# A change to a kernel

A Trainium2 kernel in raw Bass. Each change is traced through the code before it is run; then its result is given, and at the end why.

## The inputs

From the reference program:

~~~python
kernel_name = 'mk_seq_postln_d1_jaxref_r8_15bff9'
_drawn_inputs = setup_inputs
def setup_inputs(seed: int=0):
    np.random.seed(seed)
    _w = jnp.asarray
    def _L0_attn_setup():
        import jax, jax.numpy as jnp
        import numpy as np
        B, S, E, H = (2, 256, 128, 16)
        D = E // H
        key = jax.random.key(seed)
        k1, k2, k3 = jax.random.split(key, 3)
        x = jax.random.normal(k1, (B, S, E), dtype=jnp.float32)
        lim_qkv = np.sqrt(6.0 / (E + 3 * E)).astype(np.float32)
        lim_out = np.sqrt(6.0 / (E + E)).astype(np.float32)
        w_qkv = jax.random.uniform(k2, (E, 3 * E), jnp.float32, -lim_qkv, lim_qkv)
        w_out = jax.random.uniform(k3, (E, E), jnp.float32, -lim_out, lim_out)
        return {'x': x, 'w_qkv': w_qkv, 'w_out': w_out}
    _L0_attn_in = _L0_attn_setup()
    def _L0_ffn_setup():
        import jax, jax.numpy as jnp
        import numpy as np
        B, S = (4, 256)
        D_MODEL, D_FF, N_EXPERTS, TOP_K = (128, 512, 8, 2)
        T = B * S
        CAPACITY_FACTOR, MIN_CAP = (1.25, 4)
        CAP = max(int(CAPACITY_FACTOR * (T * TOP_K / N_EXPERTS)), MIN_CAP)
        key = jax.random.key(seed)
        ks = jax.random.split(key, 6)
        def w(k, shape, fan):
            return jax.random.normal(k, shape, jnp.float32) * fan ** (-0.5)
        return {'x': jax.random.normal(ks[0], (B, S, D_MODEL), jnp.float32), 'Wr': w(ks[1], (D_MODEL, N_EXPERTS), D_MODEL), 'W1': w(ks[2], (N_EXPERTS, D_MODEL, D_FF), D_MODEL), 'b1': jnp.zeros((N_EXPERTS, D_FF), jnp.float32), 'W2': w(ks[3], (N_EXPERTS, D_FF, D_MODEL), D_FF), 'b2': jnp.zeros((N_EXPERTS, D_MODEL), jnp.float32), 'fw1': w(ks[4], (D_MODEL, D_FF), D_MODEL), 'fb1': jnp.zeros((D_FF,), jnp.float32), 'fw2': w(ks[5], (D_FF, D_MODEL), D_FF), 'fb2': jnp.zeros((D_MODEL,), jnp.float32)}
    _L0_ffn_in = _L0_ffn_setup()
    _d = {'L0_attn_x': _L0_attn_in['x'], 'L0_attn_w_qkv': _L0_attn_in['w_qkv'], 'L0_attn_w_out': _L0_attn_in['w_out'], 'L0_ffn_Wr': _L0_ffn_in['Wr'], 'L0_ffn_W1': _L0_ffn_in['W1'], 'L0_ffn_b1': _L0_ffn_in['b1'], 'L0_ffn_W2': _L0_ffn_in['W2'], 'L0_ffn_b2': _L0_ffn_in['b2'], 'L0_ffn_fw1': _L0_ffn_in['fw1'], 'L0_ffn_fb1': _L0_ffn_in['fb1'], 'L0_ffn_fw2': _L0_ffn_in['fw2'], 'L0_ffn_fb2': _L0_ffn_in['fb2']}
    _x0 = _d['L0_attn_x']
    _d['L0_attn_x'] = jax.random.normal(jax.random.fold_in(jax.random.key(seed), 1), (16, 512, 128), dtype=_x0.dtype)
    del _x0
    return _d
def setup_inputs(seed=0):
    import zlib
    import numpy as np
    out = dict(_drawn_inputs(seed))
    spreads = {'L0_ffn_b1': (0.0, 0.46),
     'L0_ffn_b2': (0.0, 0.316),
     'L0_ffn_fb1': (0.0, 0.1),
     'L0_ffn_fb2': (0.0, 0.1)}
    factors = {}
    for name, (base, spread) in spreads.items():
        noise = np.random.default_rng([zlib.crc32(name.encode()), seed]).standard_normal(out[name].shape)
        drawn = base * np.exp(spread * noise) if base else spread * noise
        out[name] = jnp.asarray(drawn.astype(out[name].dtype))
    for name, factor in factors.items():
        out[name] = (out[name] * factor).astype(out[name].dtype)
    return out
~~~

## The kernel

This version passes the check below. Parts that the changes do not touch are left out, as marked.

~~~python
from contextlib import ExitStack
import concourse.bass as bass
from concourse import mybir
F32 = mybir.dt.float32
BF16 = mybir.dt.bfloat16
U32 = mybir.dt.uint32
ALU = mybir.AluOpType
ACT = mybir.ActivationFunctionType
AX = mybir.AxisListType
P = 128
BATCH, S, E = 16, 512, 128
H = 16
D = E // H
ST = S // P
SCALE = 1.0 / float(D) ** 0.5
PARTS = 3
QK_ROWS = PARTS * PARTS * D
# ... lines 18 to 20 left out
HALF = H // 2
HP = PAIRS // 2
GROUP = 4
NG = H // GROUP
VW = 32
# ... lines 26 to 29 left out
SPARE_BANK = RING_BANKS - 1
# ... lines 31 to 33 left out
UNITS = NG * ST
# ... lines 35 to 38 left out
def attention(nc, ctx, block, x_dram, wqkv_dram, wout_dram, xT_dram, ident, ident_dram, z, moments, rstd, attn_last, w_r, early_loads, choice_rows, zero, x1T_sooner):
    def sb(name, shape, dt):
        return ctx.enter_context(nc.sbuf_tensor(name, shape, dt))
    def ps(name, shape):
        return ctx.enter_context(nc.psum_tensor(name, shape, F32))
    def sem(name):
        return ctx.enter_context(nc.semaphore(name))
    rows_dram = nc.dram_tensor("qk_rows", [2, 2, PARTS, PARTS, D, H, S], BF16, kind="Internal").ap()
    w_qkv = sb("w_qkv", [P, 3 * E], F32)
    w_out = sb("w_out", [P, E], F32)
    xT = [sb(f"xT{i}", [P, S], F32) for i in range(2)]
    part = [sb(f"part{i}", [P, PARTS, S], BF16) for i in range(2)]
    whole = [sb(f"whole{i}", [P, S], F32) for i in range(2)]
    rest_ = [sb(f"rest{i}", [P, S], F32) for i in range(2)]
    q_main = [sb(f"q_main{i}", [P, PAIRS, S], BF16) for i in range(2)]
    k_main = [sb(f"k_main{i}", [P, PAIRS, S], BF16) for i in range(2)]
    q_tail = [sb(f"q_tail{i}", [P, PAIRS, S], BF16) for i in range(2)]
    k_tail = [sb(f"k_tail{i}", [P, PAIRS, S], BF16) for i in range(2)]
    v_ones = [sb(f"v_ones{i}", [P, ST, H, VW], F32) for i in range(2)]
    neg_max = [sb(f"neg_max{i}", [P, 2, HP, ST], F32) for i in range(2)]
    max_part = [sb(f"max_part{i}", [HALF * ST, PARTS, P], BF16) for i in range(2)]
# ... lines 60 to 65 stand in the diff
    tile_moments = sb("tile_moments", [P, ST, 2], F32)
    eps_col = sb("eps_col", [P, ST, 2], F32)
    attn_out = sb("attn_out", [P, ST, E], F32)
    z_stage = sb("z_stage", [P, ST, E], F32)
    minus_half = sb("attn_minus_half", [P, ST], F32)
    outT = sb("outT", [P, S], F32)
    max_ps = ps("max_ps", [P, 3, S])
    ring_ps = ps("ring_ps", [P, RING_BANKS, S])
    pv_ps = ps("pv_ps", [P, S])
    load_qkv = sem("load_qkv")
    load_ident = sem("load_ident")
    load_out = sem("load_out")
    load_x = [sem("load_x0"), sem("load_x1")]
    load_z = [sem("load_z0"), sem("load_z1")]
    tails_set = sem("tails_set")
    v_zero_set = sem("v_zero_set")
# ... lines 82 to 88 left out
    misc_wr = sem("misc_wr")
    misc_rd = sem("misc_rd")
    part1_done = sem("part1_done")
    parts_done = sem("parts_done")
    rest_done = sem("rest_done")
    part2_done = sem("part2_done")
    parts_out = sem("parts_out")
    first_x = sem("first_x")
    first_in = sem("first_in")
    first_part1 = sem("first_part1")
    stack_in = [[sem(f"stack_in{c}{h}") for h in range(2)] for c in range(2)]
    mpart1 = sem("mpart1")
    mpart2 = sem("mpart2")
    mpart3 = sem("mpart3")
    mrow_in = [sem("mrow_in0"), sem("mrow_in1")]
    stats_done = sem("stats_done")
    aggr_done = sem("aggr_done")
    moments_kept = sem("moments_kept")
# ... lines 107 to 112 stand in the diff
    zero_set = sem("zero_set")
    choice_zeroed = sem("choice_zeroed")
    rstd_done = sem("rstd_done")
    first_normed = sem("first_normed")
# ... lines 117 to 129 stand in the diff
        if b < BATCH - 1:
            return b + 1, 1 - c, (u + LEAD - H) // 2, (u + LEAD - H) % 2 * 2
        return None
    def rows_of(parity):
        return slice(RG * parity, RG * parity + RG)
    def parity_of(slot):
        return FIRST if slot == 0 else 1 - FIRST
    RING = []
    for u in range(UNITS):
        n = GROUP * u
        task = [("misc", u)] if u in TASK else []
        late = TASK.get(u, "").startswith("max")
        RING += [("exp", n), ("exp", n + 1)] + ([] if late else task) + [("exp", n + 2), ("exp", n + 3)] + (task if late else [])
    exp_place = {i: p for p, (kind, i) in enumerate(RING) if kind == "exp"}
    task_place = {i: p for p, (kind, i) in enumerate(RING) if kind == "misc"}
    DEEP_FROM = len(RING) * (BATCH - 1) + exp_place[GROUP * DEEP_UNIT]
# ... lines 146 to 153 left out
    def task_bank(b, u):
        return bank_at(b, task_place[u])
    spare_bank = ring_ps[:, SPARE_BANK, :]
# ... lines 157 to 167 left out
    def has(task, b):
        if task in ("norm1", "outT", "proj"):
            return b > 0
        if task in ("q", "k"):
            return b < BATCH - 2
        if task in ("max0", "v"):
            return b < BATCH - 1
        return True
    def tasks_before(b, u):
        n = sum(1 for v in TASK if v < u and has(TASK[v], b))
        if b >= 1:
            late = 2 if b == BATCH - 1 else 0
            return PRO + PER_BATCH * b - 3 - late + n
        return PRO + n
    def batches(body):
        for b in range(BATCH):
            body(b, b % 2)
    end = tasks_before(BATCH - 1, UNITS)
    def parts_to_dram(eng, b, c, qk):
        eng.wait_ge(parts_done, 2 * b + qk + 1)
        by_copy = rows_dram[c, qk].rearrange("n m d h s -> m (d h) n s" if qk == 0 else "m n d h s -> m (d h) n s")
        for copy in range(PARTS):
            eng.dma_start(by_copy[copy], part[qk][:, :, :]).then_inc(parts_out, 16)
# ... lines 191 to 208 left out
    def stack_load(eng, b, c, half, qks):
        eng.wait_ge(parts_out, 32 * PARTS * (b + 1))
        for qk in qks:
            main, tail = ((q_main[c], q_tail[c]), (k_main[c], k_tail[c]))[qk]
            src = rows_dram[c, qk].rearrange("n m d h s -> (n m d) h s")
            for parity in range(2):
                hs = slice(half * HALF + parity * HP, half * HALF + (parity + 1) * HP)
# ... lines 216 to 220 left out
    def _(sp):
# ... lines 222 to 242 left out
        def body(b, c):
# ... lines 244 to 247 left out
            each = 2 * TILES // BATCH
            sp.dma_start(choice_rows[:, b * each:(b + 1) * each, :], zero[:, :].unsqueeze(1).to_broadcast([P, each, E])
# ... lines 250 to 254 left out
            if b < BATCH - 2:
                for qk in (0, 1):
                    parts_to_dram(sp, b + 2, c, qk)
            if b < BATCH - 1:
                rows(b + 1, 1 - c, 0)
            if b < BATCH - 2:
# ... lines 261 to 265 left out
        sp.wait_ge(choice_zeroed, 16 * BATCH)
        sp.wait_ge(early_in, 16 * len(early_loads))
        sp.wait_ge(load_z[1], 8 * BATCH)
    @block.gpsimd
    def _(pool):
# ... lines 271 to 276 left out
        for b in (0, 1):
            pool.wait_ge(v_zero_set, b + 1)
            for sub in range(2):
                last = nc.gpsimd.memset(by_half(b)[:, :, sub, :, sub * (D + 1) + D:sub * (D + 1) + D + 1], 1.0)
            last.then_inc(v_ones_set, 1)
# ... lines 282 to 284 left out
            pool.wait_ge(part2_done, 2 * b + qk + 1)
            nc.gpsimd.tensor_tensor(part[qk][:, 2, :], rest_[qk][:, :], part[qk][:, 1, :],
                                    ALU.subtract).then_inc(parts_done, 1)
        def split(b, qk):
            pool.wait_ge(misc_rd, tasks_before(b - 2, AT["q" if qk == 0 else "k"]) + 1)
            pool.wait_ge(parts_out, 32 * PARTS * b)
            pool.wait_ge(parts_done, 2 * (b - 1) + qk + 1)
            nc.gpsimd.tensor_copy(part[qk][:, 0, :], whole[qk][:, :]).then_inc(part1_done, 1)
            pool.wait_ge(part1_done, 2 * (b - 2) + qk + 1)
            rest(b, qk)
            pool.wait_ge(rest_done, 2 * b + qk + 1)
            nc.gpsimd.tensor_copy(part[qk][:, 1, :], rest_[qk][:, :]).then_inc(part2_done, 1)
            part3(b, qk)
        def root(b):
            ts = slice(b * ST, (b + 1) * ST)
            if b == 0:
# ... lines 301 to 306 stand in the diff
            if b >= 1:
                pool.wait_ge(stats_done, b)
            zb = z[:, b * ST:(b + 1) * ST, 0:E]
            nc.gpsimd.tensor_tensor(z_stage[:, :, :], zb, attn_out[:, :, :], ALU.add).then_inc(z_staged, 1)
            pool.wait_ge(z_staged, b + 1)
            nc.gpsimd.tensor_tensor(zb, zb, attn_out[:, :, :], ALU.add).then_inc(z_kept, 1)
        pool.wait_ge(parts_done, 2)
        for qk in (0, 1):
            pool.wait_ge(misc_rd, 3 + qk + 1)
            rest(1, qk)
        for qk in (0, 1):
            part3(1, qk)
        def body(b, c):
            if b < BATCH - 2:
# ... lines 321 to 330 stand in the diff
    @block.tensor
    def _(pe):
        def claim(b, place):
            kind, of, i = last_in_bank(b, place)
            if kind == "exp":
                pe.wait_ge(exp_done, TILES_B * of + i + 1)
            elif kind == "misc":
                pe.wait_ge(misc_rd, tasks_before(of, i) + 1)
            elif kind == "max":
                pe.wait_ge(max_done, TILES_B * BATCH)
            else:
                pe.wait_ge(misc_rd, PRO)
        def t_qk(b, c, bank, qk):
            if b == 0:
                pe.wait_ge(first_x, 16)
            else:
                pe.wait_ge(load_x[c], 8 * (b + c))
            nc.tensor.matmul(bank, w_qkv[:, qk * E:(qk + 1) * E], xT[c][:, :],
                             start=True, stop=True).then_inc(misc_wr, 1)
        def t_v(c, bank):
            for t in range(ST):
                last = nc.tensor.matmul(bank[:, t * P:(t + 1) * P], xT[c][:, t * P:(t + 1) * P],
                                        w_qkv[:, 2 * E:3 * E], start=True, stop=True)
            last.then_inc(misc_wr, 1)
        def t_max(b, half, bank):
            pe.wait_ge(max_done, 64 * b + 32 * half + 32)
            nc.tensor.transpose(bank[0:HALF * ST, 0:P], neg_max[half][:, :, :, :].rearrange("p a q t -> p (a q t)"),
                                ident[:, :]).then_inc(misc_wr, 1)
        def t_norm(b, half, bank):
            pe.wait_ge(raw_done, 2 * b + half + 1)
            for t in range(ST):
# ... lines 362 to 368 stand in the diff
            last.then_inc(misc_wr, 1)
        def t_proj(bank):
            for t in range(ST):
                last = nc.tensor.matmul(bank[:, t * P:(t + 1) * P], outT[:, t * P:(t + 1) * P], w_out[:, :],
                                        start=True, stop=True)
            last.then_inc(misc_wr, 1)
        def stacks_ready(b, c, half):
            pe.wait_ge(stack_in[c][half], 64 * (b - c) + 128)
        def score_max(b, c, pair, t, slot):
            n = 2 * (ST * pair + t) + slot
            if b > 0 or n >= BANKS:
                pe.wait_ge(max_done, TILES_B * b + before_bank(n))
            rows = rows_of(parity_of(slot))
            nc.tensor.matmul(max_ps[:, n % BANKS, :], q_main[c][rows, pair, t * P:(t + 1) * P],
                             k_main[c][rows, pair, :], start=True, stop=True).then_inc(scores_a, 1)
        def score_exp(b, c, u, j):
            g, t = u // ST, u % ST
            n = GROUP * u + j
# ... lines 387 to 389 left out
        def score_tail(b, c, u, j):
            g, t = u // ST, u % ST
            n = GROUP * u + j
# ... lines 393 to 396 left out
        def pv(b, v_slot, u):
            g, t = u // ST, u % ST
            pe.wait_ge(exp_done, TILES_B * b + GROUP * u + GROUP)
            if u % HALF == 0 and (b, u) != (0, 0):
                pe.wait_ge(raw_done, 2 * b + u // HALF)
            for j in range(GROUP):
                mm = nc.tensor.matmul(pv_ps[VW * j:VW * (j + 1), :], v_ones[v_slot][:, t, g * GROUP + j, :],
                                      probs[u % 2][:, j, :], start=(u % HALF == 0), stop=(u % HALF == HALF - 1))
            mm.then_inc(pv_done, 1)
        pe.wait_ge(load_qkv, 16)
        for b in (0, 1):
            for i, product in enumerate(("q", "k", "v")[:3 if b == 0 else 2]):
                n = 3 * b + i
                if n >= RING_BANKS:
                    pe.wait_ge(misc_rd, n - RING_BANKS + 1)
# ... lines 412 to 416 left out
        for m in range(LEAD):
            if m == 0:
                pe.wait_ge(first_in, 64)
            elif m == 2 * SOON:
                stacks_ready(0, 0, 0)
            elif m == 2 * HP:
                stacks_ready(0, 0, 1)
            for i in range(2):
                for slot in range(2):
                    score_max(0, 0, m // 2, m % 2 * 2 + i, slot)
                if m == 2 * HP and i == 0:
                    pe.wait_ge(misc_rd, PRO - 1)
                    t_max(0, 0, spare_bank)
# ... lines 430 to 435 left out
            if ahead is not None:
                score_max(*ahead[0:3], ahead[3] + i, 1)
            score_tail(b, c, u, 2 * i + 1)
        def side_task(b, c, u, task):
            claim(b, task_place[u])
            bank = task_bank(b, u)
            if task == "q":
                t_qk(b + 2, c, bank, 0)
            elif task == "k":
                t_qk(b + 2, c, bank, 1)
            elif task == "v":
                t_v(1 - c, bank)
            elif task == "max0":
                t_max(b + 1, 0, bank)
            elif task == "max1":
                t_max(b, 1, bank)
# ... lines 452 to 458 stand in the diff
                t_proj(bank)
            else:
                t_norm(b, 0, bank)
        def body(b, c):
            for u in range(UNITS):
                ahead = maxima_for(b, c, u)
                if ahead is not None and ahead[2] % HP == 0 and ahead[3] == 0:
                    stacks_ready(ahead[0], ahead[1], ahead[2] // HP)
                task = TASK.get(u)
                task = task if task is not None and has(task, b) else ""
                chunk(b, c, u, 0, ahead)
                if task and not task.startswith("max"):
                    side_task(b, c, u, task)
                chunk(b, c, u, 1, ahead)
                if task.startswith("max"):
                    side_task(b, c, u, task)
                if u > 0:
                    pv(b, c, u - 1)
                elif b > 0:
                    pv(b - 1, 1 - c, UNITS - 1)
        batches(body)
        pv(BATCH - 1, 1, UNITS - 1)
        def sooner_T(k):
            pe.wait_ge(first_normed, k + 1)
            if k >= SPARE_BANK:
                pe.wait_ge(sooner_rd, k - SPARE_BANK + 1)
            for t in range(ST):
                mm = nc.tensor.transpose(ring_ps[:, k % SPARE_BANK, t * P:(t + 1) * P], z[:, k * ST + t, 0:E], ident[:, :])
            mm.then_inc(sooner_wr, 1)
        pe.wait_ge(misc_rd, end)
        sooner_T(0)
# ... lines 490 to 496 stand in the diff
        sooner_T(3)
    @block.scalar
    def _(act):
        def exps(b, u, heads):
            if 0 in heads and 16 * b + u >= 2:
                act.wait_ge(pv_done, 16 * b + u - 1)
            for j in heads:
                n = GROUP * u + j
                act.wait_ge(scores_b, TILES_B * b + n + 1)
                nc.scalar.activation(probs[u % 2][:, j, :], exp_bank(b, n), ACT.Exp,
                                     scale=SCALE).then_inc(exp_done, 1)
        def e_part1(qk, count, bank):
            act.wait_ge(misc_wr, count + 1)
            nc.scalar.copy(part[qk][:, 0, :], bank)
        def e_whole(b, qk, count, bank):
            act.wait_ge(misc_wr, count + 1)
            if b >= 1:
                act.wait_ge(rest_done, 2 * (b - 1) + qk + 1)
            nc.scalar.copy(whole[qk][:, :], bank).then_inc(misc_rd, 1)
        def e_part2(b, qk):
            act.wait_ge(rest_done, 2 * b + qk + 1)
            nc.scalar.copy(part[qk][:, 1, :], rest_[qk][:, :]).then_inc(part2_done, 1)
        def e_v(c, count, bank):
            act.wait_ge(misc_wr, count + 1)
            split = bank.rearrange("p (a s j d) -> p a s j d", s=2, j=GROUP, d=D)
            for sub in range(2):
                last = nc.scalar.copy(by_half(c)[:, :, sub, :, sub * (D + 1):sub * (D + 1) + D], split[:, :, sub, :, :])
            last.then_inc(misc_rd, 1)
        def e_max(b, half, count, bank):
            act.wait_ge(misc_wr, count + 1)
# ... lines 527 to 532 stand in the diff
        def e_z(b, count, bank):
            act.wait_ge(misc_wr, count + 1)
            if b >= 1:
                act.wait_ge(z_kept, b)
            nc.scalar.copy(attn_out[:, :, :], bank.rearrange("p (t e) -> p t e", t=ST)).then_inc(misc_rd, 1)
        def e_raw(b, half, count):
            act.wait_ge(pv_done, UNITS * b + HALF * half + HALF)
            act.wait_ge(misc_wr, count)
            nc.scalar.copy(out_raw[half][:, :], pv_ps[:, :]).then_inc(raw_done, 1)
        act.dma_start(w_qkv[:, :], wqkv_dram).then_inc(load_qkv, 16)
        for qk in (0, 1):
            act.wait_ge(misc_wr, qk + 1)
            nc.scalar.copy(part[qk][:, 0, :], first_bank(qk)).then_inc(first_part1, 1)
        parts_to_dram(act, 0, 0, 1)
        act.wait_ge(v_ones_set, 2)
        act.wait_ge(misc_rd, 2)
        e_v(0, 2, first_bank(2))
        first_load(act, 1)
        act.wait_ge(parts_out, 32 * PARTS)
        for qk in (0, 1):
            e_part1(qk, 3 + qk, first_bank(3 + qk))
            e_whole(1, qk, 3 + qk, first_bank(3 + qk))
        e_part2(1, 0)
        e_part2(1, 1)
        e_max(0, 0, PRO - 1, spare_bank)
        def side_copy(b, c, u, task):
            count, bank = tasks_before(b, u), task_bank(b, u)
            if task == "q":
                e_whole(b + 2, 0, count, bank)
            elif task == "k":
                e_whole(b + 2, 1, count, bank)
            elif task == "v":
                e_v(1 - c, count, bank)
            elif task == "max0":
# ... lines 567 to 572 stand in the diff
                e_z(b - 1, count, bank)
        def body(b, c):
            for u in range(UNITS):
                task = TASK.get(u)
                task = task if task is not None and has(task, b) else ""
                exps(b, u, (0, 1))
                if task and not task.startswith("max"):
                    side_copy(b, c, u, task)
                exps(b, u, (2, 3))
                if task.startswith("max"):
                    side_copy(b, c, u, task)
                if u == HALF:
                    e_raw(b, 0, tasks_before(b, 0))
                elif u == 0 and b > 0:
                    e_raw(b - 1, 1, tasks_before(b, 0))
        batches(body)
        e_raw(BATCH - 1, 1, end)
        act.wait_ge(sooner_wr, 2)
        nc.scalar.copy(x1T_sooner[:, 1, :], ring_ps[:, 1, :])
        e_outT(end + 1, spare_bank)
        act.wait_ge(misc_wr, end + 3)
        nc.scalar.copy(attn_last[:, :, :], spare_bank.rearrange("p (t e) -> p t e", t=ST))
    @block.vector
    def _(dve):
        def maximum(b, pair, t, slot):
            n = 2 * (ST * pair + t) + slot
            dve.wait_ge(scores_a, TILES_B * b + n + 1)
            if pair % HP == 0 and t == 0 and slot == 0 and b >= 1:
                dve.wait_ge(mpart1, 2 * b - 1 + pair // HP)
            nc.vector.tensor_reduce(neg_max[pair // HP][:, parity_of(slot), pair % HP, t:t + 1], max_ps[:, n % BANKS, :],
                                    AX.X, ALU.max, negate=True).then_inc(max_done, 1)
        def max_rest1(b, half, bank):
            n = 2 * b + half
            dve.wait_ge(mpart1, n + 1)
            nc.vector.tensor_tensor(max_rest[half][:, 0, :], bank[0:HALF * ST, 0:P], max_part[half][:, 0, :], ALU.subtract
                                    ).then_inc(misc_rd, 1)
        def max_part2(b, half, count):
            dve.wait_ge(misc_rd, count + 1)
            nc.vector.tensor_copy(max_part[half][:, 1, :], max_rest[half][:, 0, :]).then_inc(mpart2, 1)
        def max_part3(b, half):
# ... lines 613 to 631 stand in the diff
            last = nc.vector.bn_stats(tile_stats[:, t, :], z_stage[:, t, :])
            if t == ST - 1:
                last.then_inc(stats_done, 1)
        def aggregate(t):
            last = nc.vector.bn_aggr(tile_moments[:, t, :], tile_stats[:, t, :])
            if t == ST - 1:
                last.then_inc(aggr_done, 1)
        def first_norm(b):
            dve.wait_ge(rstd_done, b + 1)
            dve.wait_ge(z_kept, b + 1)
            for t in range(b * ST, (b + 1) * ST):
                last = nc.vector.tensor_scalar(z[:, t, 0:E], z[:, t, 0:E], moments[:, t, 0:1], rstd[:, t:t + 1],
                                               ALU.subtract, ALU.mult)
            last.then_inc(first_normed, 1)
        def keep_sooner(k):
            dve.wait_ge(sooner_wr, k + 1)
# ... lines 648 to 655 left out
        def first_split(qk):
# ... lines 657 to 659 left out
            dve.sem_inc(misc_rd, 1)
# ... lines 661 to 670 left out
        for m in range(LEAD):
            for n in range(4):
                maximum(0, m // 2, m % 2 * 2 + n // 2, n % 2)
                if m == 2 * HP and n == 2:
                    max_rest1(0, 0, spare_bank)
                elif m == 2 * HP and n == 3:
                    max_part2(0, 0, PRO - 1)
            if m == 2 * HP:
                max_part3(0, 0)
        def body(b, c):
            for u in range(UNITS):
                count = tasks_before(b, u)
                task, before = TASK.get(u), TASK.get(u - 1)
                task = task if task is not None and has(task, b) else ""
                before = before if before is not None and has(before, b) else ""
                done = b > 0
                if u == AGGREGATE and done:
                    dve.wait_ge(stats_done, b)
                ahead = maxima_for(b, c, u)
# ... lines 690 to 702 stand in the diff
                            max_part2(mb, half, tasks_before(b, u - 1))
                        else:
                            max_part3(mb, half)
                    if u == STATS and done:
                        stats(b - 1, t)
                    if u == AGGREGATE and done:
                        aggregate(t)
                if u == AGGREGATE and done:
                    keep_moments(b - 1)
                if b == BATCH - 1 and u >= DRAIN:
                    first_norm(u - DRAIN)
                    if u >= UNITS - (DRAIN - 2):
                        first_norm(u - 2)
                if task == "max0":
                    max_rest1(b + 1, 0, task_bank(b, u))
                elif task == "max1":
# ... lines 719 to 726 stand in the diff
TILES = BATCH * S // P
CHUNKS = BATCH
WAYS = 4
GROUPS = CHUNKS // WAYS
TOK = BATCH * S
FF, EXP, CAP = 512, 8, 320
FC = FF // P
ET = -(-CAP // P)
SLOT_TILES = EXP * CAP // P
def pieces_of(e):
    pieces, slot = [], e * CAP
    while slot < (e + 1) * CAP:
        rows = min(P - slot % P, (e + 1) * CAP - slot)
        pieces.append((slot // P, slot % P, rows, slot - e * CAP))
        slot += rows
# ... lines 742 to 764 left out
def feed_forward(nc, ctx, block, w, ident, z, moments, rstd, attn_last, w_r, fw1, fb1, sum_rows, out_dram, x1T_sooner, constants):
    def sb(name, shape, dt=F32):
        return ctx.enter_context(nc.sbuf_tensor(name, shape, dt))
    def ps(name, shape):
        return ctx.enter_context(nc.psum_tensor(name, shape, F32))
    def sem(name):
        return ctx.enter_context(nc.semaphore(name))
# ... lines 772 to 784 left out
    x1T_rest = sb("x1T_rest", [P, CHUNKS - SOONER, S])
    hidden = [sb(f"hidden{i}", [P, FC, S]) for i in range(2)]
# ... lines 787 to 795 left out
    before = [sb(f"before{i}", [P, TILES], BF16) for i in range(2)]
# ... lines 797 to 804 left out
    logitT = sb("logitT", [P, S])
# ... lines 806 to 819 left out
    tr_ps = ps("tr_ps", [P, S])
    logit_ps = ps("logit_ps", [P, S])
    h_ps = ps("h_ps", [P, FC, S])
    y_ps = ps("y_ps", [P, S])
    rank_ps = ps("rank_ps", [P, S])
# ... lines 825 to 887 left out
    def _(sp):
        for dst, src in ((fw2[:, :, :], w["fw2"].rearrange("(c p) n -> p c n", p=P)),
                         (fb2[:, :], w["fb2"].rearrange("(a n) -> a n", a=1).to_broadcast([P, E]))):
            sp.dma_start(dst, src).then_inc(ld_fb, 16)
        for dst, src in ((w1[:, :, :], w["W1"].rearrange("e p n -> p e n")), (b1[:, :, :], w["b1"]),
                         (w2[:, :, :, :].rearrange("p e c n -> p (e c) n"),
                          w["W2"].rearrange("e (c p) n -> p (e c) n", p=P)),
                         (b2[:, :, :].rearrange("p e n -> p (e n)"),
                          w["b2"].rearrange("(a e) n -> a (e n)", a=1).to_broadcast([P, EXP * E]))):
# ... lines 897 to 921 left out
    def _(pool):
# ... lines 923 to 925 left out
        last = tiles_of(CHUNKS - 1)
        nc.gpsimd.tensor_tensor(rstd[:, last], moments[:, last, 1], minus_half[:, 0:ST], ALU.pow).then_inc(last_rstd, 1)
# ... lines 928 to 950 left out
        def normalise(k, j):
            pool.wait_ge(shift2_done, j + 1)
            for tile in range(k * ST + NORM_TILES, (k + 1) * ST):
                last = nc.gpsimd.tensor_scalar(result[:, tile, :], z[:, tile, 0:E], rstd[:, tile:tile + 1],
                                               shift2[:, tile:tile + 1], ALU.mult, ALU.add)
            last.then_inc(out_ready2, 1)
        add_second(1)
        for j, (first, end) in enumerate(ROOTS):
            if j + 1 < len(ROOTS):
                add_second(ROOTS[j + 1][0] + 1)
            root(j, slice(first * ST, end * ST))
            if j > 0:
                for k in range(*ROOTS[j - 1]):
                    normalise(k, j - 1)
        normalise(CHUNKS - 2, len(ROOTS) - 1)
        for half, ts in enumerate(HALVES):
            root(len(ROOTS) + half, ts)
    @block.tensor
    def _(pe):
# ... lines 970 to 976 left out
        def router(g):
            if g * WAYS + WAYS > SOONER:
                pe.wait_ge(tr_rd, g * WAYS + WAYS - SOONER)
            for j in range(WAYS):
                mm = nc.tensor.matmul(logit_ps[VW * j:VW * (j + 1), :], w_r[:, :], x1T(g * WAYS + j),
# ... lines 982 to 1004 left out
        def layer2(k, t):
            bank = y_ps if k < EARLY else y_e[(k - EARLY) % 2]
            if t == 0:
# ... lines 1008 to 1011 left out
                elif k < EARLY + 2:
# ... lines 1013 to 1022 left out
            elif k < CHUNKS - 1 and t == ST - 1:
# ... lines 1024 to 1038 left out
        for k in range(EARLY):
            for piece in range(PIECES):
                if piece >= FC:
                    layer2(k, piece - FC)
                elif k + 1 < EARLY:
# ... lines 1044 to 1060 left out
        def expert2(e):
# ... lines 1062 to 1064 left out
            elif e == 0:
# ... lines 1066 to 1095 left out
    def _(act):
        def keep_x1T(k):
            act.wait_ge(tr_wr, k - SOONER + 1)
            nc.scalar.copy(x1T(k), tr_x[k % 2][:, :]).then_inc(tr_rd, 1)
        def keep_router(g):
            act.wait_ge(lt_wr, g + 1)
            nc.scalar.copy(logitT[:, :], logit_ps[:, :]).then_inc(lt_kept, 1)
        def keep_logits(g):
            act.wait_ge(lg_wr, g + 1)
            nc.scalar.copy(logits[:, g * WAYS * ST:(g + 1) * WAYS * ST, :].rearrange("p (j t) e -> p t j e", t=ST),
                           rank_ps[:, :].rearrange("p (t j x) -> p t j x", t=ST, x=VW)[:, :, :, 0:EXP]).then_inc(lg_kept, 1)
# ... lines 1107 to 1113 left out
        def keep_y(k):
            act.wait_ge(y_wr, place(k) + 1)
            if k < EARLY:
                nc.scalar.copy(y_fb[:, tiles_of(k), :], y_ps[:, :].rearrange("p (t e) -> p t e", t=ST)).then_inc(y_rd, 1)
# ... lines 1118 to 1133 left out
        gelus(0, S, fb1)
        for k in range(1, EARLY):
            gelus(k, S, fb1)
# ... lines 1137 to 1142 left out
        def keep_T(e):
# ... lines 1144 to 1146 left out
            nc.scalar.copy(gatheredT[:, e % 2, :, :].rearrange("p t e -> p (t e)")[:, 0:CAP],
# ... lines 1148 to 1159 left out
        root_of = [j for j, (first, end) in enumerate(ROOTS) for _ in range(first, end)]
        def normalise(k):
            act.wait_ge(shift2_done, root_of[k] + 1)
            for tile in range(k * ST, k * ST + NORM_TILES):
                last = nc.scalar.activation(result[:, tile, :], z[:, tile, 0:E], ACT.Identity,
                                            scale=rstd[:, tile:tile + 1], bias=shift2[:, tile:tile + 1])
            last.then_inc(out_ready, 1)
        gelus(place(EARLY), S, fb1)
        for k in range(EARLY + 1, CHUNKS):
            gelus(place(k), S, fb1)
            keep_y(k - 1)
            if k >= BESIDE:
                for j in range(*ROOTS[k - BESIDE]):
                    normalise(j)
        for j in range(ROOTS[CHUNKS - BESIDE][0], CHUNKS - 1):
            normalise(j)
        for half in range(2):
            normalise_last(half)
    @block.vector
    def _(dve):
# ... lines 1180 to 1184 left out
        def each(col, tiles=TILES):
            return col.unsqueeze(2).to_broadcast([P, tiles, EXP])
        vec = nc.vector
        dve.sem_inc(x1_ready, CHUNKS - 1)
        last = tiles_of(CHUNKS - 1)
        step(vec.tensor_tensor(z[:, last, 0:E], z[:, last, 0:E], attn_last[:, :, :], ALU.add))
        for t in range(ST):
            ins = vec.bn_stats(stats1[:, t, :], z[:, last.start + t, 0:E])
        step(ins)
        for t in range(ST):
            ins = vec.bn_aggr(moments[:, last.start + t, :], stats1[:, t, :])
        step(ins)
        vec.tensor_scalar(moments[:, last, 1], moments[:, last, 1], EPS, None, ALU.add).then_inc(last_eps, 1)
# ... lines 1198 to 1205 left out
        for tile in range(last.start, last.stop):
            ins = vec.tensor_scalar(z[:, tile, 0:E], z[:, tile, 0:E], moments[:, tile, 0:1], rstd[:, tile:tile + 1],
                                    ALU.subtract, ALU.mult)
        ins.then_inc(x1_ready, 1)
        n_g = TILES // GROUPS
        wide = order[:, :].unsqueeze(1).to_broadcast([P, n_g, EXP])
        def of_two(g, last):
            def both(operation):
                for i in range(2):
                    if last[i]:
                        dve.wait_ge(v, last[i])
                    done[0] += 1
                    operation(slice((g + i) * n_g, (g + i + 1) * n_g)).then_inc(v, 1)
                    last[i] = done[0]
            return both
        for g in range(0, GROUPS, 2):
# ... lines 1222 to 1226 left out
            both(lambda ts: vec.scalar_tensor_tensor(cand[:, ts, :], zc[:, ts, :], 0.0, wide, ALU.is_equal, ALU.mult))
            both(lambda ts: vec.tensor_reduce(m1[:, ts], cand[:, ts, :], AX.X, ALU.max))
            both(lambda ts: vec.tensor_tensor(oh1[:, ts, :], cand[:, ts, :], each(m1[:, ts], n_g), ALU.is_equal))
            both(lambda ts: vec.scalar_tensor_tensor(slot_of[:, ts, :], oh1[:, ts, :], -1000.0, zc[:, ts, :], ALU.mult, ALU.add))
            both(lambda ts: vec.tensor_reduce(e2[:, ts], slot_of[:, ts, :], AX.X, ALU.max))
            both(lambda ts: vec.tensor_tensor(cand[:, ts, :], slot_of[:, ts, :], each(e2[:, ts], n_g), ALU.is_equal))
            both(lambda ts: vec.tensor_tensor(cand[:, ts, :], cand[:, ts, :], wide, ALU.mult))
# ... lines 1234 to 1238 left out
        def slots_of(e):
            step(vec.tensor_tensor(keep[:, :], elig[e % 2][:, :], over_e[:, :], ALU.subtract))
            vec.scalar_tensor_tensor(slot_of[:, :, e], rank_bank(e), float(e * CAP), keep[:, :], ALU.add, ALU.mult)
        for e in range(EXP):
            step(vec.tensor_tensor(elig[e % 2][:, :], assign[:, :, e], free[:, :], ALU.mult))
# ... lines 1244 to 1247 left out
            if e == 3:
                dve.wait_ge(logit_e, 2)
                step(vec.tensor_reduce(sum8[:, :], cand[:, :, :], AX.X, ALU.add))
                step(vec.reciprocal(score[:, 0, :], sum8[:, :]))
            elif e == 4:
                step(vec.tensor_tensor(score[:, 1, :], score[:, 0, :], e2[:, :], ALU.mult))
                step(vec.tensor_tensor(den[:, :], score[:, 0, :], score[:, 1, :], ALU.add))
                step(vec.tensor_scalar(den[:, :], den[:, :], 1e-9, None, ALU.max))
            elif e == 5:
                step(vec.reciprocal(den[:, :], den[:, :]))
                step(vec.tensor_tensor(score[:, :, :], score[:, :, :], den[:, :].unsqueeze(1).to_broadcast([P, 2, TILES]),
                                       ALU.mult))
            elif e == 6:
                vec.tensor_tensor(dense[:, :, :], oh1[:, :, :], each(score[:, 0, :]), ALU.mult)
            elif e == 7:
                step(vec.tensor_tensor(zc[:, :, :], oh2[:, :, :], each(score[:, 1, :]), ALU.mult))
            dve.wait_ge(rank_wr, e + 1)
            step(vec.scalar_tensor_tensor(over_e[:, :], rank_bank(e), float(CAP), elig[e % 2][:, :], ALU.is_gt, ALU.mult))
            step(vec.tensor_tensor(free[:, :], free[:, :], over_e[:, :], ALU.subtract))
        slots_of(EXP - 1)
        vec.tensor_scalar(over[:, :], free[:, :], -1.0, 1.0, ALU.mult, ALU.add).then_inc(over_done, 1)
# ... lines 1269 to 1278 left out
        for n in range(NHOT):
# ... lines 1280 to 1283 left out
            hi = hi_c[:, c, ts].unsqueeze(2).to_broadcast([P, ONE_HOT, SLOT_TILES])
            lo = lo_c[:, c, ts].unsqueeze(2).to_broadcast([P, ONE_HOT, P])
            vec.tensor_tensor(is_hi[n % 2][:, :, :], hi, slot_hi[:, :].unsqueeze(1).to_broadcast([P, ONE_HOT, SLOT_TILES]),
                              ALU.is_equal).then_inc(hi_done, 1)
            vec.tensor_tensor(one_lo[n % 2], lo, slot_lo[:, :].unsqueeze(1).to_broadcast([P, ONE_HOT, P]), ALU.is_equal)
            dve.wait_ge(hi_done, n + 1)
            vec.tensor_tensor(one_hi[n % 2][:, :, :, :], is_hi[n % 2][:, :, :].unsqueeze(2).to_broadcast([P, ONE_HOT, NV, SLOT_TILES]),
                              token_b[:, c, ts, :].unsqueeze(3).to_broadcast([P, ONE_HOT, NV, SLOT_TILES]), ALU.mult
                              ).then_inc(hot_done, 1)
            if n == 0:
                step(vec.tensor_tensor(dense[:, :, :], dense[:, :, :], zc[:, :, :], ALU.add))
                vec.tensor_tensor(z[:, :, E:ROW], dense[:, :, :], each(free[:, :]), ALU.mult).then_inc(w_ready, 1)
        dve.wait_ge(hot_used, NHOT)
        step(vec.tensor_copy(found[:, :, :], hot_ps.rearrange("p (v t) -> p v t", v=NV)))
        vec.scalar_tensor_tensor(miss[:, :], found[:, 0, :], 0.0, spare[:, :], ALU.is_equal, ALU.mult)
        vec.scalar_tensor_tensor(dest[:, :], found[:, 1, :], float(2 * TILES), found[:, 0, :], ALU.mult, ALU.add)
        vec.scalar_tensor_tensor(row_f[:, :], found[:, 1, :], float(TILES), found[:, 0, :], ALU.mult, ALU.add)
        step(vec.tensor_scalar(second[:, :], found[:, 0, :], float(TILES), float(-TILES), ALU.is_gt, ALU.mult))
# ... lines 1302 to 1306 left out
        def add_over(k, addend):
            for tile in range(k * ST, (k + 1) * ST):
                ins = vec.scalar_tensor_tensor(z[:, tile, 0:E], addend(tile), over[:, tile:tile + 1], z[:, tile, 0:E],
                                               ALU.mult, ALU.add)
            return ins
        def early_y(k):
            dve.wait_ge(y_rd, k + 1)
            yb = y_fb[:, tiles_of(k), :]
            step(vec.tensor_tensor(yb, yb, fb2[:, :].unsqueeze(1).to_broadcast([P, ST, E]), ALU.add))
# ... lines 1316 to 1319 left out
        for e in range(EXP):
# ... lines 1321 to 1326 left out
            for tile, first, n, _ in pieces_of(e):
                rows = slice(first, first + n)
                ins = vec.tensor_scalar(gathered[rows, tile, 0:E], gathered[rows, tile, 0:E],
                                        gathered[rows, tile, E + e:E + e + 1], None, ALU.mult)
# ... lines 1331 to 1349 left out
        def last_half_y(half):
            dve.wait_ge(last_y, half + 1)
            for tile in range(HALVES[half].start, HALVES[half].stop):
                t = tile - LAST_TILES
                ins = vec.scalar_tensor_tensor(z[:, tile, 0:E], last_banks[half][:, t * P:(t + 1) * P],
                                               over[:, tile:tile + 1], z[:, tile, 0:E], ALU.mult, ALU.add)
# ... lines 1356 to 1364 left out
        def scale_and_shift(j, ts):
            dve.wait_ge(rstd2_done, j + 1)
            vec.scalar_tensor_tensor(shift2[:, ts], moments[:, ts, 0], -1.0, rstd[:, ts], ALU.mult, ALU.mult
                                     ).then_inc(shift2_done, 1)
        tiles_in = [slice(first * ST, end * ST) for first, end in ROOTS]
        for j, (first, end) in enumerate(ROOTS):
            for k in range(first, end):
# ... lines 1372 to 1377 left out
        for half in range(2):
            last_half_y(half)
            statistics(HALVES[half])
        for half in range(2):
# ... lines 1382 to 1384 left out
            vec.tensor_scalar(result[:, tile, :], z[:, tile, 0:E], rstd[:, tile:tile + 1], shift2[:, tile:tile + 1],
                              ALU.mult, ALU.add).then_inc(last_ready, 1)
def program(nc, x, w_qkv, w_out, w, out):
    sum_rows = nc.dram_tensor("sum_rows", [SUM_ROWS, E], F32, kind="Internal").ap()
    choice_rows = sum_rows[0:2 * TOK, :].rearrange("(p r) e -> p r e", p=P)
    with (nc.sbuf_tensor("z", [P, TILES, ROW], F32) as z, nc.sbuf_tensor("moments", [P, TILES, 2], F32) as moments,
          nc.sbuf_tensor("rstd", [P, TILES], F32) as rstd, nc.sbuf_tensor("attn_last", [P, ST, E], F32) as attn_last,
          nc.sbuf_tensor("ident", [P, P], F32) as ident, nc.sbuf_tensor("zero_row", [P, E], F32) as zero,
          nc.sbuf_tensor("w_r", [P, VW], F32) as w_r, nc.sbuf_tensor("x1T_sooner", [P, SOONER, S], F32) as x1T_sooner,
# ... lines 1394 to 1411 left out
def kernel(**inputs):
# ... lines 1413 to 1419 left out
    w_qkv = np.asarray(inputs["L0_attn_w_qkv"]).reshape(E, 3, H, D)
# ... lines 1421 to 1438 left out
    out = nc.dram_tensor("out_0", (BATCH, S, E), F32, kind="ExternalOutput").ap()
# ... lines 1440 to 1443 left out
~~~

## The check

Each version is built for the chip and then run in the instruction-level simulator with its race detector on. The run must end, and the outputs must be finite and agree with the reference within bounds. A version can fail by a data race, a semaphore race, a deadlock, NaN or inf, wrong values, a read of memory that it has not written, or a refusal by the build. The simulator fills memory that was never written with NaN and refuses most reads of bytes that still belong to an earlier tile.

## Change 1, to the kernel above

~~~diff
--- before.py
+++ after.py
@@ -60,6 +60,7 @@
     max_rest = [sb(f"max_rest{i}", [HALF * ST, 2, P], F32) for i in range(2)]
     probs = [sb(f"probs{i}", [P, GROUP, S], F32) for i in range(2)]
     out_raw = [sb(f"out_raw{i}", [P, S], F32) for i in range(2)]
+    norm_tok = [sb(f"norm_tok{i}", [P, S], F32) for i in range(2)]
     inv_den = sb("inv_den", [P, ST, GROUP, 2], F32)
     out_tok = [sb(f"out_tok{i}", [P, ST, H, D], F32) for i in range(2)]
     tile_stats = sb("tile_stats", [P, ST, 6], F32)
@@ -107,6 +108,7 @@
     z_staged = sem("z_staged")
     z_kept = sem("z_kept")
     inv_done = sem("inv_done")
+    normed = sem("normed")
     w_r_zero = sem("w_r_zero")
     early_in = sem("early_in")
     minus_half_set = sem("minus_half_set")
@@ -117,13 +119,23 @@
     sooner_wr = sem("sooner_wr")
     sooner_rd = sem("sooner_rd")
     x_tok = x_dram.rearrange("b (t p) e -> b p t e", p=P)
-    AT = {"norm1": 2, "outT": 3, "max1": 4, "proj": 6, "q": 7, "k": 9, "norm0": 10, "max0": 12, "v": 14}
+    AT = {"norm1": 2, "max1": 4, "outT": 5, "proj": 7, "q": 8, "k": 9, "norm0": 10, "max0": 12, "v": 14}
     STATS, AGGREGATE = AT["k"], AT["v"]
     TASK = {u: task for task, u in AT.items()}
     PRO = 6
     PER_BATCH = len(AT)
     def by_half(b):
         return v_ones[b][:, :, :, :].rearrange("p t (q s j) w -> p (t q) s j w", s=2, j=GROUP)
+    def by_head(bank):
+        return bank.rearrange("p (t j w) -> p t j w", t=ST, w=VW)[:, :, :, 0:2 * (D + 1)].rearrange(
+            "p t j (s x) -> p t j s x", x=D + 1)
+    def heads_of(c, half):
+        return out_tok[c][:, :, half * HALF:(half + 1) * HALF, :].rearrange("p t (s j) d -> p t j s d", s=2)
+    def normalise(engine, c, half, products):
+        for sub in range(2):
+            last = engine.tensor_tensor(heads_of(c, half)[:, :, :, sub, :], by_head(products)[:, :, :, sub, 0:D],
+                                        inv_den[:, :, :, sub].unsqueeze(3).to_broadcast([P, ST, GROUP, D]), ALU.mult)
+        return last
     def maxima_for(b, c, u):
         if u < H - LEAD:
             return b, c, (u + LEAD) // 2, (u + LEAD) % 2 * 2
@@ -301,6 +313,11 @@
                 pool.wait_ge(minus_half_set, 1)
             pool.wait_ge(moments_kept, b + 1)
             nc.gpsimd.tensor_tensor(rstd[:, ts], moments[:, ts, 1], minus_half[:, :], ALU.pow).then_inc(rstd_done, 1)
+        def norm(b, c, half):
+            pool.wait_ge(inv_done, 2 * b + half + 1)
+            if b >= 2:
+                pool.wait_ge(misc_rd, tasks_before(b - 1, AT["outT"]) + 1)
+            normalise(nc.gpsimd, c, half, norm_tok[half]).then_inc(normed, 1)
         def sum_z(b, c):
             pool.wait_ge(load_z[c], 8 * (b - c) + 16)
             pool.wait_ge(misc_rd, tasks_before(b + 1, AT["proj"]) + 1)
@@ -321,10 +338,12 @@
                 pool.wait_ge(misc_wr, 3 if b == 0 else tasks_before(b - 1, AT["v"]) + 1)
                 pool.dma_start(xT[c][:, :], xT_dram[b + 2]).then_inc(load_x[c], 16)
             if b > 0:
+                norm(b - 1, 1 - c, 1)
                 sum_z(b - 1, 1 - c)
             for qk in (0, 1):
                 if b < BATCH - 2:
                     split(b + 2, qk)
+            norm(b, c, 0)
             if b > 0:
                 root(b - 1)
         batches(body)
@@ -362,7 +381,9 @@
                 last = nc.tensor.transpose(bank[:, t * P:(t + 1) * P], out_raw[half][:, t * P:(t + 1) * P],
                                            ident[:, :])
             last.then_inc(misc_wr, 1)
-        def t_outT(c, bank):
+        def t_outT(b, c, bank):
+            if b < BATCH - 1:
+                pe.wait_ge(normed, 2 * b + 2)
             for t in range(ST):
                 last = nc.tensor.transpose(bank[:, t * P:(t + 1) * P],
                                            out_tok[c][:, t, :, :].rearrange("p h d -> p (h d)"), ident[:, :])
@@ -452,7 +473,7 @@
             elif task == "norm1":
                 t_norm(b - 1, 1, bank)
             elif task == "outT":
-                t_outT(1 - c, bank)
+                t_outT(b - 1, 1 - c, bank)
             elif task == "proj":
                 if b == 1:
                     pe.wait_ge(load_out, 16)
@@ -490,7 +511,7 @@
         t_norm(BATCH - 1, 1, spare_bank)
         sooner_T(1)
         pe.wait_ge(misc_rd, end + 1)
-        t_outT(1, spare_bank)
+        t_outT(BATCH - 1, 1, spare_bank)
         sooner_T(2)
         pe.wait_ge(misc_rd, end + 2)
         t_proj(spare_bank)
@@ -527,6 +548,11 @@
             if b >= 1:
                 act.wait_ge(mrow_in[half], 48 * b)
             nc.scalar.copy(max_part[half][:, 0, :], bank[0:HALF * ST, 0:P]).then_inc(mpart1, 1)
+        def e_norm(b, half, count, bank):
+            act.wait_ge(misc_wr, count + 1)
+            if b >= 1:
+                act.wait_ge(normed, 2 * (b - 1) + half + 1)
+            nc.scalar.copy(norm_tok[half][:, :], bank).then_inc(misc_rd, 1)
         def e_outT(count, bank):
             act.wait_ge(misc_wr, count + 1)
             nc.scalar.copy(outT[:, :], bank).then_inc(misc_rd, 1)
@@ -567,6 +593,10 @@
                 e_max(b + 1, 0, count, bank)
             elif task == "max1":
                 e_max(b, 1, count, bank)
+            elif task == "norm1":
+                e_norm(b - 1, 1, count, bank)
+            elif task == "norm0":
+                e_norm(b, 0, count, bank)
             elif task == "outT":
                 e_outT(count, bank)
             elif task == "proj":
@@ -613,19 +643,12 @@
             dve.wait_ge(mpart2, 2 * b + half + 1)
             nc.vector.tensor_tensor(max_part[half][:, 2, :], max_rest[half][:, 0, :], max_part[half][:, 1, :], ALU.subtract
                                     ).then_inc(mpart3, 1)
-        def by_head(bank):
-            return bank.rearrange("p (t j w) -> p t j w", t=ST, w=VW)[:, :, :, 0:2 * (D + 1)].rearrange(
-                "p t j (s x) -> p t j s x", x=D + 1)
-        def invert(count, bank):
-            dve.wait_ge(misc_wr, count + 1)
-            nc.vector.reciprocal(inv_den[:, :, :, :], by_head(bank)[:, :, :, :, D]).then_inc(inv_done, 1)
-        def normalise(b, c, half, bank):
-            dve.wait_ge(inv_done, 2 * b + half + 1)
-            heads = out_tok[c][:, :, half * HALF:(half + 1) * HALF, :].rearrange("p t (s j) d -> p t j s d", s=2)
-            for sub in range(2):
-                last = nc.vector.tensor_tensor(heads[:, :, :, sub, :], by_head(bank)[:, :, :, sub, 0:D],
-                                               inv_den[:, :, :, sub].unsqueeze(3).to_broadcast([P, ST, GROUP, D]), ALU.mult)
-            last.then_inc(misc_rd, 1)
+        def invert(b, half, count, products):
+            n = 2 * b + half
+            dve.wait_ge(misc_rd, count + 1)
+            if n > 0:
+                dve.wait_ge(normed, n)
+            nc.vector.reciprocal(inv_den[:, :, :, :], by_head(products)[:, :, :, :, D]).then_inc(inv_done, 1)
         def stats(b, t):
             if t == 0:
                 dve.wait_ge(z_staged, b + 1)
@@ -690,13 +713,10 @@
                 for t in range(ST):
                     if ahead is not None:
                         maximum(ahead[0], ahead[2], ahead[3] + t // 2, t % 2)
-                    if task.startswith("norm"):
-                        if t == 1:
-                            invert(count, task_bank(b, u))
-                        elif t == 2 and task == "norm1":
-                            normalise(b - 1, 1 - c, 1, task_bank(b, u))
-                        elif t == 2:
-                            normalise(b, c, 0, task_bank(b, u))
+                    if task == "norm1" and t == 2:
+                        invert(b - 1, 1, count, norm_tok[1])
+                    elif task == "norm0" and t == 2:
+                        invert(b, 0, count, norm_tok[0])
                     if before.startswith("max") and t < 2:
                         mb, half = (b + 1, 0) if before == "max0" else (b, 1)
                         if t == 0:
@@ -719,8 +739,11 @@
                     max_rest1(b, 1, task_bank(b, u))
         batches(body)
         keep_sooner(0)
-        invert(end, spare_bank)
-        normalise(BATCH - 1, 1, 1, spare_bank)
+        dve.wait_ge(misc_wr, end + 1)
+        dve.wait_ge(normed, 2 * BATCH - 1)
+        nc.vector.reciprocal(inv_den[:, :, :, :], by_head(spare_bank)[:, :, :, :, D]).then_inc(inv_done, 1)
+        dve.wait_ge(inv_done, 2 * BATCH)
+        normalise(nc.vector, 1, 1, spare_bank).then_inc(misc_rd, 1)
         first_norm(BATCH - 2)
         keep_sooner(2)
         keep_sooner(3)
~~~

### Trace

1. The diff, hunk by hunk.
 - `norm_tok`: two new [P, S] F32 SBUF tiles, 2 KiB per partition each.
 - `normed`: new semaphore.
 - `AT`: outT moves 3 to 5, proj 6 to 7, q 7 to 8. max1 stays at 4, k at 9. `by_head`, `heads_of` and `normalise` are hoisted, and `normalise` takes an engine.
 - Pool `norm`: waits `inv_done` and, from batch 2, `misc_rd`; writes `out_tok`; increments `normed`. It is called twice per body.
 - PE `t_outT`: gains a wait on `normed`; its two call sites change.
 - ACT `e_norm`: copies a ring bank to `norm_tok` and increments `misc_rd`.
 - DVE `invert`: reads `norm_tok`, waits `misc_rd` and `normed`. DVE `normalise` leaves the loop; the last half stays on DVE.

2. Space and operands. Growth is 4 KiB per partition; `ROW` and several sizes are left out, so no total is formed. Pool now reads `norm_tok`, `inv_den` and writes `out_tok`, all SBUF. The Trainium skill's PSUM page says GpSimd cannot touch PSUM, and the PSUM operand `spare_bank` goes only to `normalise(nc.vector, ...)`. `norm_tok` is written whole by `nc.scalar.copy(norm_tok[half][:, :], bank)` before `invert` waits `misc_rd` at `count + 1`. Legal.

3. Counts of `normed`. Pool order: norm(0,half 0) gives 1; in body 1, norm(0,1) gives 2 and norm(1,0) gives 3; in body 15, norm(14,1) gives 30 and norm(15,0) gives 31. `t_outT(b - 1, ...)` in body 1 waits 2*0+2 = 2: both halves of batch 0. `invert(b, half)` waits n = 2b+half, so `inv_den` has been consumed by all earlier norms. `e_norm` waits 2(b-1)+half+1, the previous user of that `norm_tok`; that Pool norm itself waited for the reciprocal that read the same tile. The tail waits `2 * BATCH - 1` = 31. All agree.

4. `out_tok` overwrite. norm(b, c, half) for b >= 2 waits `tasks_before(b - 1, AT["outT"]) + 1`, the outT task that transposed batch b-2. The final outT skips `normed`, but PE first waits `misc_rd` at `end + 1`, raised by the DVE normalise that followed normed >= 31. Ordered, provided `misc_rd` values mean what they count.

5. Deadlock? Body b on Pool: norm(b-1,1) needs DVE unit 2; sum_z needs proj at unit 7; the splits need q at 8 and k at 9; norm(b,0) needs unit 10; root(b-1) needs `moments_kept` after unit 14. PE's outT at unit 5 needs norm(b-1,1), whose predecessors on Pool all belong to earlier units. DVE `stats` at unit 9 needs `z_staged`, after unit 7. No cycle.

6. Who raises `misc_rd`, and in which order? q, k, v, outT, proj, norm0 and norm1 now raise it on ACT; max0 and max1 raise it on DVE, in `max_rest1`. A wait for count+1 identifies task number count if every task's increment is ordered after the previous task's. In a batch that has every task, the places to test are those where a DVE task is followed by an ACT task: max1 (4) to outT (5), and max0 (12) to v (14).

7. Ring places. The unit list puts an early task after two exps and a max task after four. With tasks at 2, 4, 5: unit 0 holds places 0-3, unit 1 holds 4-7, unit 2 holds 8,9,norm1 10,11,12; unit 3 holds 13-16; unit 4 holds 17-20 and max1 at 21; unit 5 holds 22, 23, outT 24, then 25, 26. PSUM has 8 banks; `max_ps` takes 3 and `pv_ps` takes 1, so `ring_ps` has at most 4. `bank_at`, the value of `RING_BANKS` and `last_in_bank` are left out; `k % SPARE_BANK` beside `spare_bank` and five prologue products cycling over `RING_BANKS` fit a ring of four.

8. Is outT ordered after max1's release? In a four-bank ring, place 24 claims what place 20 left, an exp: its wait is on `exp_done`. Places 22 and 23 claim 18 and 19, exps too. Place 25 is the first to claim max1's bank, and it is issued after outT, in chunk 1. Before the change max1 was at 22 and proj in unit 6, while place 26 in unit 5 already waited for max1's `misc_rd`: a whole unit stood between. That separation is gone.

9. Can another chain supply the order? PE in `chunk(5, 0)` issues two `score_max`, each waiting `max_done`. With three banks in `max_ps`, the second, number N+1, needs maximum N-2 finished. On DVE unit 4 ends with maximum N-1 and only then `max_rest1(b, 1, task_bank(b, u))`. So `max_done` does not cover it. In ACT, `e_max` comes earlier than `e_outT`, but `e_max` raises only `mpart1`; it does not wait for DVE's read. The new `pe.wait_ge(normed, 2 * b + 2)` reaches back to `invert` at DVE unit 2, before `max_rest1` of unit 4. None closes it.

10. Body 1 with numbers, PRO = 6: tasks_before(1, 4) = 6 + 9 - 3 + 1 = 13, and outT's count is 14. After norm1 `misc_rd` is 13. DVE's `max_rest1` should make 14, ACT's `e_outT` 15. With no order, `e_outT` may make 14 first. The waits for 14 are DVE's `max_part2(mb, half, tasks_before(b, u - 1))`, which then reads `max_rest[half][:, 0, :]`, and PE's claim of place 25. Either increment can meet both.

11. Consequences. `max_part2` could start on the wrong increment. The VectorE page warns that the DRAIN does not make a same-engine read-after-write safe, so this wait is the needed guard. The claim of place 25 could let PE write the bank that `max_rest1` still reads. On an ordinary schedule the DVE release probably comes first, yet the order is accidental.

12. max0 to v: unit 13 stands between, where max0's bank is claimed after at most four places, ahead of v at unit 14. k to norm0 is now all ACT, in one queue. norm1 to max1: PE claims norm1's bank at place 14, with a `misc_rd` wait, before unit 4. These hold.

13. Weighing. Space, operands, `normed` counts and progress close. The fault is the order of two increments of `misc_rd` at units 4 and 5, from batch 1 on: the DVE release of max1 and the ACT release of outT are unordered while waits for the lower value depend on the first. The bank and `max_rest` races follow from that same wait. It rests on a four-bank ring; with three banks place 24 would itself claim place 21 and close the gap. The forecast is a semaphore race.

Verdict before the run: it fails with a semaphore race (chance of passing: 16 in 100).

### Result

The version failed with a semaphore race.

~~~text
SemaphoreRace: Activation (I-8656) increments semaphore 117:misc_rd from 14 to 15 and is not ordered after DVE (I-11543)'s wait for it >= 14, which can be met by DVE (I-11539) (incremented it to 14) and also by this update: on hardware the wait may pass after either.
~~~

## Trying a fix

Steps 8 to 10 found it. DVE (I-11539) is max1's release in `max_rest1`, DVE (I-11543) the wait for 14 in `max_part2`, and Activation (I-8656) `e_outT`'s step from 14 to 15. Making ACT wait for `count` before its release orders it after every earlier one.

~~~diff
--- before.py
+++ after.py
@@ -555,4 +555,5 @@
             nc.scalar.copy(norm_tok[half][:, :], bank).then_inc(misc_rd, 1)
         def e_outT(count, bank):
+            act.wait_ge(misc_rd, count)
             act.wait_ge(misc_wr, count + 1)
             nc.scalar.copy(outT[:, :], bank).then_inc(misc_rd, 1)
~~~

ACT's outT release now follows all `count` earlier releases, so neither `max_part2` nor a bank claim can pass on it. DVE's `max_rest1` of unit 4 needs only `e_max` and scores already issued, so no cycle appears; in the tail PE has waited for `end + 1` before the transpose. max0 to v likely holds through the claim in unit 13. Remaining risk: a fault in later batches that the early stop hid. Chance of passing: 85 in 100.

The patched version passed the check.

The pass confirms that max1's release before outT's is enough. The patch cures the fault, although no chip ran it. It gives up an overlap: ACT's outT copy can no longer precede `max_rest1`. "needs only" omits DVE's earlier `invert`, whose `normed` wait PE's own wait in `t_outT` already covers. The same wait on PE in `t_outT` would also do. The max0 claim, marked likely, rests on left-out lines.

## Why change 1 failed

For a wait for at least a count, an increment that it did not count is safe when it is ordered after the wait, or after the increments that the wait counted. Here outT's release was ordered after neither. This is a settled rule of the check, and the patch supplies the second order.

In the first kernel the next task after `max1` was `proj` at unit 6. There, in batches 1 to 14, `chunk(6, 0)` issues `score_max` numbers that, with three banks for the maxima, need maxima which in-order DVE runs after the wait in `max_part2`. In batch 15 no maxima are left by then, since `t_max` at unit 4 has waited for all 64 * 16 of them. The order there likely came from PE's claim of max1's bank, which rests on left-out lines.

Harm on a chip is unsettled (not run). In batches 1 to 14 a maximum separates the write of `max_rest` from its read, which the VectorE page measured as enough. In batch 15 no instruction stands between `max_rest1` and `max_part2`, so only the wait guards that read. PE's early claim of the bank depends on `RING_BANKS`, left out.

The trace in hindsight. Right, and by the real cause. Steps 9 and 10 decided it: the maxima that PE waits for do not cover `max_rest1`, and the counts of batch 1 are those that the run reported. Step 9's two `score_max` in `chunk(5, 0)` exist in batches 0 to 14 only, which leaves its conclusion for batch 1 as it is. As to a chip, step 11 is too wide on one point: it calls the wait the needed guard against the same-engine read-after-write, which is so in batch 15, while in batches 1 to 14 a maximum stands between the two instructions, and the VectorE page measured one intervening op as enough. The first result settles step 6's doubt about a DVE release followed by an ACT release at units 4 and 5. Steps 7, 8, 10, 12 and 13 rested in part on a four-bank ring, and step 9 on three banks for the maxima; `RING_BANKS`, `bank_at` and `before_bank` are left out. The bank and `max_rest` races of step 11 were not reported. The patched version orders outT's release after max1's, which removes the wrong-increment cause of both.

To carry over. When side tasks that share one counting semaphore are rescheduled, check each pair of neighbouring tasks released by different engines: where a wait counts the earlier release and not the later one, the later release must be ordered after the earlier one's release or after the waits that count it, by a wait of its own or by a chain that already stands in the code.
